# A change to a kernel

A Trainium2 kernel in raw Bass. Each change is traced through the code before it is run; then its result is given, and at the end why.

## The inputs

From the reference program:

~~~python
kernel_name = 'mk_conv_seq_d2_conv_nhwc512_r4_3c9ce2'
~~~

The reference program's inputs, by name, type and shape:

~~~text
x: float32 [4, 32, 32, 128]
L0_conv_attn_mask: float32 [16, 64, 64]
L0_conv_norm1_g: float32 [128]
L0_conv_norm1_b: float32 [128]
L0_conv_qkv_w: float32 [384, 128]
L0_conv_qkv_b: float32 [384]
L0_conv_proj_w: float32 [128, 128]
L0_conv_proj_b: float32 [128]
L0_conv_norm2_g: float32 [128]
L0_conv_norm2_b: float32 [128]
L0_conv_fc1_w: float32 [1024, 128]
L0_conv_fc1_b: float32 [1024]
L0_conv_fc2_w: float32 [128, 512]
L0_conv_fc2_b: float32 [128]
L1_conv_Wq: float32 [128, 16]
L1_conv_bq: float32 [16]
L1_conv_Wk: float32 [128, 16]
L1_conv_bk: float32 [16]
L1_conv_Wv: float32 [128, 128]
L1_conv_bv: float32 [128]
L1_conv_gamma: float32 [1]
~~~

## The kernel

This version passes the check below. Parts that the changes do not touch are left out, as marked.

~~~python
from contextlib import ExitStack
import concourse.bass as bass
import numpy as np
from concourse import mybir
F32 = mybir.dt.float32
F16 = mybir.dt.float16
BF16 = mybir.dt.bfloat16
ALU = mybir.AluOpType
ACT = mybir.ActivationFunctionType
AX = mybir.AxisListType
B, H, W, DIM = 4, 32, 32, 128
WIN, SHIFT = 8, 4
HEADS, HD = 16, 8
NWIN = (H // WIN) * (W // WIN)
WTOK = WIN * WIN
PAIRS = NWIN * B // 2
TOK = B * H * W
CHUNK = 512
CHUNKS = TOK // CHUNK
TPC = CHUNK // 128
HIDDEN = 4 * DIM
HBLK = HIDDEN // 128
CQK = DIM // 8
NB = H * W
BT = NB // 128
EPS = 1e-5
WSCALE = 64.0
MSCALE = 256.0
RSCALE = 1024.0
ROWS = 32
HP = HEADS // 2
MAXROW = 3 * HD
def at(start, size):
    return bass.ds(start, size)
def build(nc, t):
    ctx = ExitStack()
    with ctx:
        def sb(name, shape, dt=F32):
            return ctx.enter_context(nc.sbuf_tensor(name, shape, dt))
        def sem(name):
            return ctx.enter_context(nc.semaphore(name))
# ... lines 42 to 91 left out
        mask_f = until_mlp.enter_context(nc.sbuf_tensor("mask_f", [128, 2, NWIN, WTOK], F32))
        mask16 = until_mlp.enter_context(nc.sbuf_tensor("mask16", [128, 3, 2, NWIN, WTOK], BF16))
        xn_all = until_mlp.enter_context(nc.sbuf_tensor("xn_all", [128, PAIRS, 2, 128], F16))
        v_hi = until_mlp.enter_context(nc.sbuf_tensor("v_hi", [128, 2, HP, 2, 2, HD + 1], F16))
        v_lo = until_mlp.enter_context(nc.sbuf_tensor("v_lo", [128, 2, HP, 2, 2, HD + 1], F16))
        q_rows = until_mlp.enter_context(nc.sbuf_tensor("q_rows", [128, 2, HEADS, ROWS], F16))
        k_rows = until_mlp.enter_context(nc.sbuf_tensor("k_rows", [128, 2, HEADS, ROWS], F16))
        k_t = until_mlp.enter_context(nc.sbuf_tensor("k_t", [128, 2, 4, 4, 128], F16))
        ps = ctx.enter_context(nc.psum_tensor("ps", [128, 8, 512], F32))
# ... lines 101 to 162 left out
        def wait(eng, s, value):
            if not isinstance(value, int) or value > 0:
                eng.wait_ge(s, value)
        block = ctx.enter_context(nc.Block())
        REST = ((fc1_w, "fc1_w"), (fc1_b, "fc1_b"), (fc2_w, "fc2_w"), (ident, "ident"), (proj_b, "proj_b"),
                (cols, "cols"), (fg_w, "fg_w"), (fg_b, "fg_b"), (wv, "wv"), (ones, "ones"))
        REST_LOADS = 16 * len(REST)
# ... lines 170 to 192 left out
        AT_BANK, PRJ_BANK, YT_BANK, OUT_BANK = 4, 5, 0, 7
        GATE_BANK, UP_BANK = (1, 2), (3, 6)
        def in_range(c, lag):
            return not isinstance(c, int) or 0 <= c - lag < CHUNKS
        def mlp_pool(pool):
            def rstd_of(c, u):
# ... lines 199 to 206 left out
            def low_of_a(c, u):
                pool.wait_ge(a_hi, c + 1)
                wait(pool, a_turned, c - 1)
                pool.tensor_tensor(al[:, u].rearrange("p t d -> p (t d)"),
                                   a_all[:, at(c * TPC, TPC)].rearrange("p t e h d -> p (t e h d)"),
                                   ah[:, u].rearrange("p t d -> p (t d)"), ALU.subtract).then_inc(a_lo, 1)
            def low_of_y(c, u):
                pool.wait_ge(l2_hi, c + 1)
                wait(pool, l2_turned, c - 1)
                pool.tensor_tensor(yl[:, u, :], yn[:, u, :], yh[:, u, :], ALU.subtract).then_inc(l2_lo, 1)
            def residual(c, u):
                pool.wait_ge(rest_loaded, REST_LOADS)
                wait(pool, x1_ready, c - 1)
                pool.tensor_tensor(xb[:, u], x_all[:, at(c * TPC, TPC)],
                                   proj_b[:].unsqueeze(1).broadcast_to([128, TPC, DIM]), ALU.add).then_inc(xb_ready, 1)
            def body(c, u):
                if in_range(c, 0):
                    rstd_of(c, u)
                if in_range(c, -1):
                    low_of_a(c + 1, 1 - u)
                if in_range(c, 0):
                    low_of_y(c, u)
                if in_range(c, -1):
                    residual(c + 1, 1 - u)
# ... lines 231 to 243 left out
            def pads():
                pool.wait_ge(xb_ready, 3)
                for k, (rows, value) in enumerate(((f_rows[64:128], 0.0), (g_rows[64:128], 0.0), (mh[:], 0.0),
                                                   (g_rows[64:65], MSCALE), (g_rows[96:97], 1.0))):
                    wait(pool, pads_set, k)
                    pool.memset(rows, value).then_inc(pads_set, 1)
                pool.wait_ge(pads_set, 5)
            return body, early, pads
        def mlp_pe(pe):
            def fc1(b, v, k):
                if k == 0:
                    pe.wait_ge(l2_ready, b + 1)
                for block_, bank, done, used in ((HBLK + k, GATE_BANK[k % 2], gate_done, silu_done),
                                                 (k, UP_BANK[k % 2], up_done, h_done)):
                    wait(pe, used, b * HBLK + k - 1)
                    for n, (ws, ys) in enumerate(((0, 0), (1, 0), (0, 1))):
                        last = pe.matmul(ps[:, bank, :], fc1_w16[:, ws, 128 * block_:128 * block_ + 128],
                                         y_t[:, v, ys, :], start=(n == 0), stop=(n == 2))
                    last.then_inc(done, 1)
            def fc2(b, k):
                if k == 0:
                    wait(pe, x2_done, b)
                pe.wait_ge(h_done, b * HBLK + k + 1)
                pe.matmul(ps[:, OUT_BANK, :], fc2_ws[:, k, :], hid[:, k % 2, :], start=(k == 0), stop=False,
                          skip_group_check=True).then_inc(h_used, 1)
            def project(c, u):
                pe.wait_ge(at_ready, c + 1)
                wait(pe, x1_ready, c)
                for k in range(TPC):
                    for n, (xs, ws) in enumerate(((0, 0), (0, 1), (1, 0))):
                        last = pe.matmul(ps[:, PRJ_BANK, 128 * k:128 * k + 128], a_t[:, u, k, xs, :],
                                         proj_w16[:, ws, :], start=(k == 0 and n == 0), stop=(n == 2),
                                         skip_group_check=True)
                last.then_inc(prj_done, 1)
            def turn_a_waits(c):
                pe.wait_ge(a_lo, c + 1)
                wait(pe, at_ready, c)
            def turn_a(u):
                out = ps[:, AT_BANK, :].bitcast(F16).rearrange("p (t s q) -> p t s q", t=TPC, s=2)
                for s, src in enumerate((ah, al)):
                    for k in range(TPC):
                        for e in range(2):
                            for r in range(2):
                                rows = slice(64 * r, 64 * r + 64)
                                last = pe.transpose(out[rows, k, s, 64 * e:64 * e + 64],
                                                    src[rows, u, k, 64 * e:64 * e + 64], ident16[rows, rows])
                last.then_inc(a_turned, 1)
            def turn_y(c, u):
                pe.wait_ge(l2_lo, c + 1)
                wait(pe, l2_ready, c)
                out = ps[:, YT_BANK, :].bitcast(F16).rearrange("p (s t q) -> p s t q", s=2, t=TPC)
                for s, src in enumerate((yh, yl)):
                    for k in range(TPC):
                        last = pe.transpose(out[:, s, k, :], src[:, u, 128 * k:128 * k + 128], ident16[:])
                last.then_inc(l2_turned, 1)
            def body(c, u):
                v = 1 - u
                if in_range(c, 0):
                    project(c, u)
                if in_range(c, 1):
                    for k in range(HBLK):
                        fc1(c - 1, v, k)
                        if 1 <= k < HBLK - 1:
                            fc2(c - 1, k - 1)
                if in_range(c, -1):
                    turn_a_waits(c + 1)
                if in_range(c, 1):
                    fc2(c - 1, HBLK - 2)
                if in_range(c, -1):
                    turn_a(v)
                if in_range(c, 0):
                    turn_y(c, u)
                if in_range(c, 1):
                    fc2(c - 1, HBLK - 1)
                    for k in range(TPC):
                        last = pe.matmul(ps[:, OUT_BANK, 128 * k:128 * k + 128], x1[:, v, k, :], ident[:],
                                         start=False, stop=True, skip_group_check=True)
                    last.then_inc(mlp_done, 1)
            def early(left):
# ... lines 323 to 332 left out
                if left == 0:
                    turn_y(0, 0)
                    turn_a_waits(1)
                    turn_a(1)
            return body, early
        def mlp_dve(dve):
            def hidden(b, k):
# ... lines 340 to 357 left out
            def statistics(c, u):
                dve.wait_ge(l2_stats, c * 2 + 1)
                dve.memset(wait_here[:], 0.0)
                for k in range(TPC):
                    last = dve.bn_aggr(mv2[:, u, k, :], stats2[:, u, k, :])
                last.then_inc(l2_stats, 1)
# ... lines 364 to 370 left out
            def turned_a(c, u):
                dve.wait_ge(a_turned, c + 1)
                wait(dve, prj_done, c - 1)
                dve.tensor_copy(a_t[:, u].rearrange("p t s q -> p (t s q)"), ps[:, AT_BANK, :].bitcast(F16))\
                    .then_inc(at_ready, 1)
            def turned_y(c, u):
                dve.wait_ge(l2_turned, c + 1)
                dve.tensor_copy(y_t[:, u].rearrange("p s q -> p (s q)"), ps[:, YT_BANK, :].bitcast(F16))\
                    .then_inc(l2_ready, 1)
            def body(c, u):
                if in_range(c, 0):
                    residual_sum(c, u)
                if in_range(c, 1):
                    hidden(c - 1, 0)
                if in_range(c, 0):
                    statistics(c, u)
                if in_range(c, 1):
                    hidden(c - 1, 1)
                if in_range(c, 0):
                    normalise(c, u)
                if in_range(c, 1):
                    hidden(c - 1, 2)
                    hidden(c - 1, 3)
                if in_range(c, -1):
                    turned_a(c + 1, 1 - u)
                if in_range(c, 0):
                    turned_y(c, u)
            def early(left):
# ... lines 399 to 412 left out
                if left == 0:
                    turned_y(0, 0)
                    turned_a(1, 1)
            return body, early
        def mlp_act(act):
            def gate(b, k):
                act.wait_ge(gate_done, b * HBLK + k + 1)
                wait(act, h_done, b * HBLK + k - 1)
                act.activation(sg[:, k % 2, :], ps[:, GATE_BANK[k % 2], :], ACT.Silu,
                               bias=fc1_bias[:, HBLK + k:HBLK + k + 1], scale=1.0 / WSCALE).then_inc(silu_done, 1)
            def high_of_a(c, u):
                act.wait_ge(norm_done, min(c * TPC + TPC, PAIRS) if isinstance(c, int) else PAIRS)
                wait(act, a_turned, c - 1)
                wait(act, a_lo, c - 1)
# ... lines 427 to 429 left out
            def high_of_y(c, u):
                act.wait_ge(l2_norm, c + 1)
                wait(act, l2_turned, c - 1)
                act.activation(yh[:, u, :], yn[:, u, :], ACT.Copy).then_inc(l2_hi, 1)
            def body(c, u):
                if in_range(c, 2):
                    act.wait_ge(mlp_done, c - 1)
                    act.activation(x2_all[:, :, at(c * 2 - 4, 2), :],
                                   ps[:, OUT_BANK, :].rearrange("p (w b q) -> p b w q", w=2, b=B),
                                   ACT.Identity, bias=cols[:, 0:1], scale=1.0).then_inc(x2_done, 1)
                if in_range(c, 1):
                    gate(c - 1, 0)
                    gate(c - 1, 1)
                if in_range(c, -1):
                    high_of_a(c + 1, 1 - u)
                if in_range(c, 1):
                    gate(c - 1, 2)
                if in_range(c, 0):
                    high_of_y(c, u)
                if in_range(c, 1):
                    gate(c - 1, 3)
            def early(left):
# ... lines 452 to 460 left out
                if left == 1:
                    high_of_a(1, 1)
                    high_of_y(0, 0)
                    act.activation(fc2_ws[:].rearrange("p k d -> p (k d)"), fc2_w[:].rearrange("p k d -> p (k d)"),
                                   ACT.Copy, scale=1.0 / WSCALE).then_inc(fc2_w_ready, 1)
            return body, early
        with ExitStack() as st:
            def tmp(name, shape, dt=F32):
                return st.enter_context(nc.sbuf_tensor(name, shape, dt))
# ... lines 470 to 496 left out
            FIRST, LAST = -2, PAIRS + 2
            LOOP_FROM, LOOP_TO = 4, PAIRS - 2
            EARLY = 3
            def nothing(c):
                pass
# ... lines 502 to 511 left out
            def first_steps(eng, body, norm=nothing, low=nothing, turn=nothing):
                peeled(body, norm, low, turn, range(FIRST, 0))
# ... lines 514 to 521 left out
            def steps(eng, body, mlp_early, **parts):
                first_steps(eng, body, **parts)
                other_steps(eng, body, mlp_early, **parts)
            def valid(n, lag):
                return not isinstance(n, int) or 0 <= n - lag < PAIRS
            def turned_keys(copy, u, groups):
                for j in groups:
                    rows = slice(ROWS * j, ROWS * j + ROWS)
                    last = copy(k_t[rows, u, j], t1_ps[rows, 1])
                return last
            ATTN = ((sel33, "sel33"), (rope, "rope"), (identb, "identb"), (proj_w, "proj_w"))
            @block.sync
            def _(sp):
                for c in range(CHUNKS):
                    sp.dma_start(x_all[:, TPC * c:TPC * c + TPC, :],
                                 t["x"][:, TPC * c:TPC * c + TPC, :]).then_inc(x_loaded[c], 16)
                for dst, name in REST:
                    sp.dma_start(dst[:], t[name]).then_inc(rest_loaded, 16)
            @block.tensor
            def _(pe):
                def ln_turn(c):
                    pe.wait_ge(ln_lo, c + 1)
                    wait(pe, ln_ready, c)
                    out = ps[:, PV_BANK, :].bitcast(F16).rearrange("p (t s q) -> p t s q", s=2, t=TPC)
                    for s, src in enumerate((xh, xl)):
                        for k in range(TPC):
                            last = pe.transpose(out[:, k, s, :], src[:, c % 2, 128 * k:128 * k + 128], ident16[:])
# ... lines 549 to 561 left out
                def project(out, i, cols):
                    for n, (xs, ws) in enumerate(((0, 0), (0, 1), (1, 0))):
                        pe.matmul(out, xn_all[:, at(i, 1), xs, :].rearrange("p a q -> p (a q)"),
                                  qkv_w16[:, ws, cols], start=(n == 0), stop=False, skip_group_check=True)
                    return pe.matmul(out, sel33[:], qkv_b16[:, cols], start=False, stop=True,
                                     skip_group_check=True)
                def scores(bank, left, right, w, side, parts):
                    for part in range(parts):
                        for b in range(2):
                            mm = mask16[:, part, side, at(w, 1), :].broadcast_to([128, 8, WTOK])
                            pe.matmul(ps[:, bank + b, :].rearrange("p (h k) -> p h k", h=8), identb[:], mm,
                                      start=(part == 0), stop=False, skip_group_check=True)
                    for h in range(HEADS):
                        for e in range(2):
                            last = pe.matmul(
                                ps[64 * e:64 * e + 64, bank + h // 8, WTOK * (h % 8):WTOK * (h % 8) + WTOK],
                                left(h, e), right(h, e), start=False, stop=True, skip_group_check=True)
                    return last
                def turn(out, rows):
                    for c in range(4):
                        last = pe.transpose(out[:, c, :], rows[:, 4 * c:4 * c + 4, :].rearrange("p h r -> p (h r)"),
                                            ident16[:])
                    return last
                def body(n, it, u, parts):
                    v = 1 - u
                    def queries(buf, par):
                        return lambda h, e: buf[:, par, h // 4, 64 * e:64 * e + 64]
                    def keys(par):
                        return lambda h, e: k_t[:, par, h % 4, h // 4, 64 * e:64 * e + 64]
                    if valid(n, -2):
                        wait(pe, rope_done, n + 2)
                        pe.wait_ge(ln_ready, (n + 2) // TPC + 1 if isinstance(n, int) and n < LOOP_FROM else CHUNKS)
                        project(qkv_ps[:, 0:2 * DIM], n + 2, slice(0, 2 * DIM)).then_inc(qk_done, 1)
                    if valid(n, 0):
                        wait(pe, kd_ready, n + 1)
                        wait(pe, ka_ready, n + 1)
                        wait(pe, max_done, n)
                        scores(S_BANK, queries(q_t, u), keys(u), it, 0, parts).then_inc(s_done, 1)
                    if valid(n, 1):
                        wait(pe, q2_ready, n)
                        wait(pe, exp_done, n - 1)
                        scores(ST_BANK, keys(v), queries(q_t2, v), it if u else it - 1, 1, parts).then_inc(st_done, 1)
                    if valid(n, -1):
                        wait(pe, lo_done, n + 2)
                        wait(pe, kd_ready, n + 1)
                        wait(pe, ka_ready, n + 1)
                        turn(t1_ps[:, 0], q_rows[:, v])
                        turn(t1_ps[:, 1], k_rows[:, v]).then_inc(t1_done, 1)
                    if valid(n, 3):
                        wait(pe, plo_done, n - 2)
                        wait(pe, norm_done, n - 3)
                        pe.wait_ge(ln_ready, CHUNKS)
                        for hp in range(HP):
                            out = pv_ps[:, hp].rearrange("p e r d -> p (e r d)")
                            for k, (p, w) in enumerate(((p_hi, v_hi), (p_hi, v_lo), (p_lo, v_hi))):
                                last = pe.matmul(out, p[:, v, 2 * hp:2 * hp + 2, :].rearrange("p h q -> p (h q)"),
                                                 w[:, v, hp].rearrange("p e r d -> p (e r d)"),
                                                 start=(k == 0 and hp == 0), stop=(k == 2), skip_group_check=True)
                        last.then_inc(pv_done, 1)
                    if valid(n, 1):
                        wait(pe, vlo_done, n - 1)
                        wait(pe, q2_ready, n)
                        project(v_ps, n - 1, slice(2 * DIM, 3 * DIM)).then_inc(v_done, 1)
                    if valid(n, 0):
                        wait(pe, mlo_done, n + 1)
                        wait(pe, q2_ready, n)
                        turn(t2_ps, q_rows[:, u]).then_inc(t2_done, 1)
# ... lines 629 to 638 left out
            def _(dve):
                for rows in (k_t, q_rows, k_rows):
                    dve.memset(rows[:].bitcast(F32), 0.0).then_inc(rows_set, 1)
                dve.wait_ge(rows_set, 3)
                dve.memset(k_rows[:, :, :, MAXROW:MAXROW + 2], MSCALE).then_inc(rows_set, 1)
# ... lines 644 to 690 left out
                def body(n, it, u):
                    v = 1 - u
                    if valid(n, -2):
                        dve.wait_ge(qk_done, n + 3)
                        wait(dve, r_done, n + 1)
                        x = qkv_ps[:, 0:2 * DIM].rearrange("p (a h d) -> p a h d", a=2, h=HEADS)
                        for dst, k in ((ta, 0), (tb, 1)):
                            last = dve.tensor_tensor(dst[:, u], x,
                                                     rope[:, k].unsqueeze(2).broadcast_to([128, 2, HEADS, HD]), ALU.mult)
                        last.then_inc(rope_done, 1)
                    if valid(n, 0):
                        dve.wait_ge(s_done, n + 1)
                        dve.tensor_reduce(mx[:, u, :], ps[:, S_BANK:S_BANK + 2, :].rearrange("p b (h k) -> p (b h) k", h=8),
                                          AX.X, ALU.max).then_inc(max_done, 1)
                        dve.wait_ge(max_done, n + 1)
                        hi = q_rows[:, u, :, MAXROW]
                        lo = q_rows[:, u, :, MAXROW + 1]
                        dve.tensor_scalar(hi, mx[:, u, :], -1.0 / MSCALE, None, ALU.mult).then_inc(mhi_done, 1)
                        dve.wait_ge(mhi_done, n + 1)
                        dve.scalar_tensor_tensor(out=lo, in0=mx[:, u, :], scalar=-1.0 / MSCALE, in1=hi,
                                                 op0=ALU.mult, op1=ALU.subtract).then_inc(mlo_done, 1)
                    if valid(n, 2):
                        dve.wait_ge(vhi_done, n - 1)
                        for e in range(2):
                            rows = slice(64 * e, 64 * e + 64)
                            last = dve.tensor_tensor(
                                v_lo[rows, u, :, e, :, 0:HD], v_ps[rows, :].rearrange("p (h r d) -> p h r d", r=2, d=HD),
                                v_hi[rows, u, :, e, :, 0:HD], ALU.subtract)
                        last.then_inc(vlo_done, 1)
                    if valid(n, -1):
                        dve.wait_ge(t1_done, n + 2)
                        dve.tensor_copy(q_t[:, v], t1_ps[:, 0]).then_inc(qt_ready, 1)
                        turned_keys(dve.tensor_copy, v, (0, 1)).then_inc(kd_ready, 1)
                    if valid(n, 3):
                        i = n - 3
                        dve.wait_ge(pv_done, n - 2)
                        for r in range(2):
                            rows = slice(64 * r, 64 * r + 64)
                            last = dve.reciprocal(rec[rows, v], pv_ps[rows, :, :, r, HD])
                        last.then_inc(rec_done, 1)
                        dve.wait_ge(rec_done, n - 2)
                        for r in range(2):
                            rows = slice(64 * r, 64 * r + 64)
                            last = dve.tensor_tensor(
                                a_all[rows, at(i, 1)].rearrange("p a e h d -> p h (a e) d"),
                                pv_ps[rows, :, :, r, 0:HD],
                                rec[rows, v].unsqueeze(3).broadcast_to([64, HP, 2, HD]), ALU.mult)
                        last.then_inc(norm_done, 1)
                steps(dve, body, mlp_dve(dve)[1], norm=norm)
            @block.scalar
            def _(act):
# ... lines 742 to 748 left out
                def copy(out, in_):
                    return act.activation(out, in_, ACT.Copy)
                def ln_hi_of(c):
                    act.wait_ge(ln_norm, c + 1)
                    if c >= 2:
                        act.wait_ge(ln_turned, c - 1)
                        act.wait_ge(ln_lo, c - 1)
                    copy(xh[:, c % 2, :], xn[:, c % 2, :]).then_inc(ln_hi, 1)
                def ln_turned_of(c):
                    act.wait_ge(ln_turned, c + 1)
                    copy(xn_all[:, TPC * c:TPC * c + TPC].rearrange("p t s q -> p (t s q)"),
                         ps[:, PV_BANK, :].bitcast(F16)).then_inc(ln_ready, 1)
# ... lines 761 to 783 left out
                def body(n, it, u):
                    v = 1 - u
                    if valid(n, 1):
                        act.wait_ge(st_done, n)
                        wait(act, plo_done, n - 2)
                        act.activation(e_buf[:, v], ps[:, ST_BANK:ST_BANK + 2, :].rearrange("p b (h q) -> p (b h) q", h=8),
                                       ACT.Exp).then_inc(exp_done, 1)
                    if valid(n, -1):
                        act.wait_ge(qt_ready, n + 2)
                        turned_keys(copy, v, (2, 3)).then_inc(ka_ready, 1)
                    if valid(n, 0):
                        act.wait_ge(t2_done, n + 1)
                        copy(q_t2[:, u], t2_ps).then_inc(q2_ready, 1)
                    if valid(n, 1):
                        act.wait_ge(v_done, n)
                        wait(act, pv_done, n - 2)
                        for e in range(2):
                            rows = slice(64 * e, 64 * e + 64)
                            last = copy(v_hi[rows, v, :, e, :, 0:HD],
                                        v_ps[rows, :].rearrange("p (h r d) -> p h r d", r=2, d=HD))
                        last.then_inc(vhi_done, 1)
                    if valid(n, -2):
                        act.wait_ge(r_done, n + 3)
                        copy(q_rows[:, u, :, 0:16].rearrange("p h (r d) -> p h r d", r=2),
                             rot[:, u, 0].unsqueeze(2).broadcast_to([128, HEADS, 2, HD]))
                        copy(k_rows[:, u].rearrange("p h (r d) -> p h r d", d=HD)[:, :, 0:3:2, :],
                             rot[:, u, 1].unsqueeze(2).broadcast_to([128, HEADS, 2, HD])).then_inc(hi_done, 1)
                    if valid(n, 1):
                        act.wait_ge(exp_done, n)
                        wait(act, pv_done, n - 2)
                        copy(p_hi[:, v], e_buf[:, v]).then_inc(phi_done, 1)
                steps(act, body, mlp_act(act)[1], norm=ln_hi_of, turn=ln_turned_of)
            @block.gpsimd
            def _(pool):
                for k, (part, value) in enumerate(((v_hi[:], 0.0), (v_lo[:], 0.0),
                                                   (v_hi[0:64, :, :, 0, :, HD:HD + 1], WSCALE),
                                                   (v_hi[64:128, :, :, 1, :, HD:HD + 1], WSCALE))):
# ... lines 821 to 833 left out
                def ln_lo_of(c):
                    pool.wait_ge(ln_hi, c + 1)
                    if c >= 2:
                        pool.wait_ge(ln_turned, c - 1)
                    pool.tensor_tensor(xl[:, c % 2, :], xn[:, c % 2, :], xh[:, c % 2, :], ALU.subtract)\
                        .then_inc(ln_lo, 1)
# ... lines 840 to 869 left out
                def body(n, it, u):
                    v = 1 - u
                    if valid(n, -1):
                        pool.wait_ge(hi_done, n + 2)
                        pool.tensor_tensor(q_rows[:, v, :, 16:24], rot[:, v, 0], q_rows[:, v, :, 0:8], ALU.subtract)
                        pool.memset(q_rows[:, v, :, MAXROW:MAXROW + 2], 0.0)
                        pool.tensor_tensor(k_rows[:, v, :, 8:16], rot[:, v, 1], k_rows[:, v, :, 0:8], ALU.subtract)\
                            .then_inc(lo_done, 1)
                    if valid(n, -2):
                        pool.wait_ge(rope_done, n + 3)
                        wait(pool, hi_done, n + 1)
                        pool.tensor_tensor(
                            rot[:, u].rearrange("p a h (s d) -> p (a h) s d", s=2),
                            ta[:, u].rearrange("p a h (s d) -> p (a h) s d", s=2),
                            tb[:, u].rearrange("p a h (s d) -> p (a h) s d", s=2)[:, :, ::-1, :], ALU.add)\
                            .then_inc(r_done, 1)
                    if valid(n, 2):
                        pool.wait_ge(phi_done, n - 1)
                        pool.tensor_tensor(p_lo[:, u], e_buf[:, u], p_hi[:, u], ALU.subtract).then_inc(plo_done, 1)
                steps(pool, body, mlp_pool(pool)[1], norm=norm, low=ln_lo_of)
        until_mlp.close()
        x2_all = sb("x2_all", [128, B, NWIN, WTOK])
        sg = sb("sg", [128, 2, CHUNK])
        hid = sb("hid", [128, 2, CHUNK])
        f_rows = sb("f_rows", [128, 2, NB], F16)
        g_rows = sb("g_rows", [128, 2, NB], F16)
        mh = sb("mh", [128, BT, 64], F16)
        def mlp_steps(eng, body, pads=lambda: None):
            body(1, 1)
            pads()
            with eng.Fori(1, CHUNKS // 2 - 1) as it:
                for u in range(2):
                    body(it * 2 + u, u)
            for c in range(CHUNKS - 2, CHUNKS + 2):
                body(c, c % 2)
        @block.gpsimd
        def _(pool):
            body, early, pads = mlp_pool(pool)
            mlp_steps(pool, body, pads)
        @block.tensor
        def _(pe):
            body, early = mlp_pe(pe)
            pe.wait_ge(fc1_w_lo, 1)
            pe.wait_ge(fc2_w_ready, 1)
            pe.wait_ge(fc1_b_ready, 2)
            mlp_steps(pe, body)
        @block.vector
        def _(dve):
            body, early = mlp_dve(dve)
            mlp_steps(dve, body)
        @block.scalar
        def _(act):
            body, early = mlp_act(act)
            act.wait_ge(fc1_b_ready, 2)
            mlp_steps(act, body)
        xg_done = sem("xg_done")
        fg_done = sem("fg_done")
        fg_hi = sem("fg_hi")
        fg_ready = sem("fg_ready")
        v4_done = sem("v4_done")
        v4_ready = sem("v4_ready")
        s4_done = sem("s4_done")
        max4_done = sem("max4_done")
        mh_tmp = sem("mh_tmp")
        mh_ready = sem("mh_ready")
        mq_ready = sem("mq_ready")
        mt_done = sem("mt_done")
        mrow_ready = sem("mrow_ready")
        st4_done = sem("st4_done")
        exp4_done = sem("exp4_done")
        eh_done = sem("eh_done")
        el_done = sem("el_done")
        v4_lo = sem("v4_lo")
        sum4_done = sem("sum4_done")
        pv4_done = sem("pv4_done")
        rrow_ready = sem("rrow_ready")
        rec4_done = sem("rec4_done")
        r_turned = sem("r_turned")
        div_done = sem("div_done")
        o_ready = sem("o_ready")
        stored = [sem(f"stored{u}") for u in range(2)]
        E_BUFS, H_BUFS = 4, 3
        VSCALE = 16.0
        with ExitStack() as st:
            def tmp(name, shape, dt=F32):
                return st.enter_context(nc.sbuf_tensor(name, shape, dt))
            xg = tmp("xg", [128, 2, NB])
            gbv = tmp("gbv", [128, 1])
            fg_bm = tmp("fg_bm", [64, 2])
            fgh = tmp("fgh", [64, 2, NB], F16)
            val = tmp("val", [128, 2, 2, BT, DIM], F16)
            mx = tmp("mx4", [128, BT])
            mq = tmp("mq", [128, BT])
            e4 = tmp("e4", [128, E_BUFS, NB])
            eh = tmp("eh", [128, H_BUFS, NB], F16)
            el = tmp("el", [128, H_BUFS, NB], F16)
            e_sum = tmp("e_sum", [128, 2, NB], F16)
            den = tmp("den", [128, 2, BT])
            r_rows = tmp("r_rows", [128, NB])
            gamma_s = tmp("gamma_s", [128, 1])
            rec4 = tmp("rec4", [128, BT])
            rh = tmp("rh", [128, 2, 2, BT], F16)
            o4 = tmp("o4", [128, 2, 512])
            ob = tmp("ob", [128, 2, NB])
            LAG = 2
            S4, AUX, ST4, PV4 = 0, 6, 2, 4
            S_PAIR = (S4, AUX)
            S_FIRST = (S4, PV4, AUX, ST4)
            def two(bank, rows=slice(0, 128)):
                return ps[rows, bank:bank + 2, :].rearrange("p a b -> p (a b)")
            def low_weights(eng, key):
                wait(eng, pv4_done, key - H_BUFS + 1)
                eng.tensor_tensor(el[:, key % H_BUFS, :], e4[:, key % E_BUFS, :], eh[:, key % H_BUFS, :],
                                  ALU.subtract).then_inc(el_done, 1)
            def output(eng, b, half, u, k):
                eng.wait_ge(xg_done, b + 1)
                eng.wait_ge(stored[u], half * 32 + 32)
                eng.wait_ge(div_done, b * 2 + k + 1)
                eng.tensor_tensor(ob[:, u, 512 * k:512 * k + 512], o4[:, k, :], xg[:, u, 512 * k:512 * k + 512],
                                  ALU.add).then_inc(o_ready, 1)
            def st_bank(n, nxt):
                return ST4 if nxt else (ST4, AUX)[n % 2]
            def s_bank(n, cur):
                return S_PAIR[n % 2] if cur else S_FIRST[n % 4]
            def steps(eng, body):
                for b in range(-1, B):
                    body(b, b // 2, b % 2, b >= 0, b + 1 < B)
            @block.tensor
            def _(pe):
                pe.wait_ge(pads_set, 5)
                pe.wait_ge(x2_done, CHUNKS)
                def tokens(b, first, count):
                    return x2_all[:, b].rearrange("p w q -> p (w q)")[:, first:first + count]
                def out4(b, u, m):
                    pe.wait_ge(el_done, b * BT + m + 1)
                    if m == 0:
                        wait(pe, div_done, b * 2)
                    for n, (part, weights) in enumerate(((0, eh), (1, eh), (0, el))):
                        for k in range(2):
                            last = pe.matmul(ps[:, PV4 + k, :], val[:, u, part, m, :],
                                             weights[:, (b * BT + m) % H_BUFS, 512 * k:512 * k + 512],
                                             start=(m == 0 and n == 0), stop=(m == BT - 1 and n == 2),
                                             skip_group_check=True)
                    last.then_inc(pv4_done, 1)
                def project_fg(k, bank, b):
                    for n in range(2):
                        last = pe.matmul(ps[0:64, bank + n, :], fg_w[:, k, :], tokens(b, 512 * n, 512),
                                         start=True, stop=True)
                    last.then_inc(fg_done, 1)
                def body(b, half, u, cur, nxt):
                    v = 1 - u
                    if nxt:
                        wait(pe, sum4_done, b * BT + BT - 1)
                        project_fg(0, S4, b + 1)
                    if cur:
                        pe.wait_ge(mh_ready, b * BT + BT)
                        pe.wait_ge(sum4_done, b * BT + BT)
                        for n in range(BT):
                            last = pe.matmul(ps[64:128, S4 + n // 4, 128 * (n % 4):128 * (n % 4) + 128], mh[:, n, :],
                                             ident16[:], start=(n % 4 == 0), stop=True, skip_group_check=True)
                        last.then_inc(mt_done, 1)
                    if nxt:
                        wait(pe, rrow_ready, b)
                        if b == 0:
                            pe.wait_ge(sum4_done, BT)
                        project_fg(1, ST4, b + 1)
                        wait(pe, sum4_done, b * BT + BT)
                        for n in range(BT):
                            last = pe.matmul(ps[:, AUX + n // 4, 128 * (n % 4):128 * (n % 4) + 128],
                                             tokens(b + 1, 128 * n, 128), wv[:], start=(n % 4 == 0), stop=True,
                                             skip_group_check=True)
                        last.then_inc(v4_done, 1)
                        pe.wait_ge(fg_ready, b * 2 + 4)
                    for n in range(BT):
                        if cur:
                            if n == 0:
                                pe.wait_ge(mrow_ready, b + 1)
                            wait(pe, exp4_done, b * BT + n - (0 if nxt or n == 0 else 1))
                            for k in range(2):
                                last = pe.matmul(ps[:, st_bank(n, nxt) + k, :], g_rows[:, u, 128 * n:128 * n + 128],
                                                 f_rows[:, u, 512 * k:512 * k + 512], start=True, stop=True)
                            last.then_inc(st4_done, 1)
                            if n >= LAG:
                                out4(b, u, n - LAG)
                        if nxt:
                            if n == 0:
                                pe.wait_ge(fg_ready, b * 2 + 4)
                            ahead = 2 if cur else 4
                            if s_bank(n, cur) == AUX and n < ahead:
                                pe.wait_ge(v4_lo, b + 2)
                            if n >= ahead:
                                pe.wait_ge(sum4_done, b * BT + BT + n - ahead + 1)
                            for m in range(2):
                                last = pe.matmul(ps[:, s_bank(n, cur) + m, :], f_rows[0:64, v, 128 * n:128 * n + 128],
                                                 g_rows[0:64, v, 512 * m:512 * m + 512], start=True, stop=True)
                            last.then_inc(s4_done, 1)
                    if cur:
                        for m in range(BT - LAG, BT - 1):
                            out4(b, u, m)
                        pe.wait_ge(rec4_done, b * 3 + 3)
                        pe.wait_ge(exp4_done, b * BT + BT)
                        for n in range(BT):
                            for k in range(2):
                                last = pe.matmul(ps[:, ST4 + n // 4, 128 * (n % 4):128 * (n % 4) + 128],
                                                 rh[:, u, k, n:n + 1].broadcast_to([128, 128]), ident16[:],
                                                 start=(n % 4 == 0 and k == 0), stop=(k == 1), skip_group_check=True)
                        last.then_inc(r_turned, 1)
                        out4(b, u, BT - 1)
                steps(pe, body)
            @block.vector
            def _(dve):
                dve.wait_ge(pads_set, 5)
                dve.tensor_tensor(gbv[:], cols[:, 1:2], cols[:, 2:3], ALU.mult).then_inc(pads_set, 1)
                dve.tensor_scalar(gamma_s[:], cols[:, 1:2], 1.0 / (RSCALE * VSCALE), None, ALU.mult).then_inc(pads_set, 1)
                dve.tensor_tensor(fg_bm[:], fg_b[:, 0:2], fg_b[:, 2:4], ALU.mult).then_inc(pads_set, 1)
                dve.wait_ge(pads_set, 8)
                def maximum_hi(tile, n):
                    dve.wait_ge(max4_done, tile + 1)
                    dve.tensor_scalar(mh[:, n, 0:1], mx[:, n:n + 1], 1.0 / MSCALE, None, ALU.mult).then_inc(mh_tmp, 1)
                def maximum_lo(tile, n):
                    dve.wait_ge(mh_tmp, tile + 1)
                    dve.scalar_tensor_tensor(out=mh[:, n, 32:33], in0=mh[:, n, 0:1], scalar=-MSCALE,
                                             in1=mx[:, n:n + 1], op0=ALU.mult, op1=ALU.add).then_inc(mh_ready, 1)
                def maximum_sum(tile, n):
                    dve.wait_ge(mh_ready, tile + 1)
                    dve.scalar_tensor_tensor(out=mq[:, n:n + 1], in0=mh[:, n, 0:1], scalar=MSCALE,
                                             in1=mh[:, n, 32:33], op0=ALU.mult, op1=ALU.add).then_inc(mq_ready, 1)
                def body(b, half, u, cur, nxt):
                    v = 1 - u
                    if cur:
                        dve.wait_ge(mt_done, b + 1)
                        dve.tensor_copy(f_rows[64:128, u, :], two(S4, slice(64, 128))).then_inc(mrow_ready, 1)
                    if nxt:
                        for k, (rows, bank) in enumerate(((f_rows, S4), (g_rows, ST4))):
                            dve.wait_ge(fg_hi, b * 2 + k + 3)
                            dve.scalar_tensor_tensor(out=rows[0:64, v, :], in0=two(bank, slice(0, 64)),
                                                     scalar=fg_b[:, k:k + 1], in1=fgh[:, k, :], op0=ALU.add,
                                                     op1=ALU.subtract).then_inc(fg_ready, 1)
                        dve.wait_ge(v4_ready, b + 2)
                        dve.scalar_tensor_tensor(out=val[:, v, 1].rearrange("p n d -> p (n d)"), in0=two(AUX),
                                                 scalar=VSCALE, in1=val[:, v, 0].rearrange("p n d -> p (n d)"),
                                                 op0=ALU.mult, op1=ALU.subtract).then_inc(v4_lo, 1)
                    for n in range(BT):
                        if cur:
                            key = b * BT + n
                            dve.wait_ge(exp4_done, key + 1)
                            wait(dve, pv4_done, key - H_BUFS + 1)
                            dve.tensor_copy(eh[:, key % H_BUFS, :], e4[:, n % E_BUFS, :]).then_inc(eh_done, 1)
                            if not nxt:
                                dve.wait_ge(eh_done, key + 1)
                                if n == 0:
                                    dve.wait_ge(el_done, key)
                                low_weights(dve, key)
                        if nxt:
                            tile = b * BT + BT + n
                            dve.wait_ge(s4_done, tile + 1)
                            dve.tensor_reduce(mx[:, n:n + 1], two(s_bank(n, cur)), AX.X, ALU.max, negate=True)\
                                .then_inc(max4_done, 1)
                            if not cur and n >= 1:
                                maximum_lo(tile - 1, n - 1)
                            maximum_hi(tile, n)
                            if not cur and n >= 1:
                                maximum_sum(tile - 1, n - 1)
                            if cur or n == BT - 1:
                                maximum_lo(tile, n)
                                maximum_sum(tile, n)
                    if cur:
                        dve.wait_ge(rrow_ready, b + 1)
                        wait(dve, o_ready, b * 2)
                        dve.wait_ge(pv4_done, b * BT + BT)
                        for k in range(2):
                            dve.tensor_tensor(o4[:, k, :], ps[:, PV4 + k, :], r_rows[:, 512 * k:512 * k + 512], ALU.mult)\
                                .then_inc(div_done, 1)
                            if not nxt:
                                output(dve, b, half, u, k)
                    if nxt:
                        dve.wait_ge(sum4_done, b * BT + 2 * BT)
                        dve.reciprocal(rec4[:], den[:, v, :]).then_inc(rec4_done, 1)
                        dve.wait_ge(rec4_done, b * 3 + 4)
                        dve.tensor_scalar(rh[:, v, 0, :], rec4[:], RSCALE, None, ALU.mult).then_inc(rec4_done, 1)
                        dve.wait_ge(rec4_done, b * 3 + 5)
                        dve.scalar_tensor_tensor(out=rh[:, v, 1, :], in0=rec4[:], scalar=RSCALE, in1=rh[:, v, 0, :],
                                                 op0=ALU.mult, op1=ALU.subtract).then_inc(rec4_done, 1)
                steps(dve, body)
            @block.scalar
            def _(act):
                act.wait_ge(pads_set, 8)
                def body(b, half, u, cur, nxt):
                    v = 1 - u
                    if nxt:
                        for k, bank in enumerate((S4, ST4)):
                            act.wait_ge(fg_done, b * 2 + k + 3)
                            wait(act, fg_ready, b * 2 + 2)
                            act.activation(fgh[:, k, :], two(bank, slice(0, 64)), ACT.Identity,
                                           bias=fg_bm[:, k:k + 1], scale=fg_b[:, 2 + k:3 + k]).then_inc(fg_hi, 1)
                        act.wait_ge(v4_done, b + 2)
                        act.activation(val[:, v, 0].rearrange("p n d -> p (n d)"), two(AUX), ACT.Copy, scale=VSCALE)\
                            .then_inc(v4_ready, 1)
                    for m in range(BT + 1):
                        if cur and m < BT:
                            act.wait_ge(st4_done, b * BT + m + 1)
                            wait(act, el_done, b * BT + m - E_BUFS + 1)
                            act.activation(e4[:, m % E_BUFS, :], two(st_bank(m, nxt)), ACT.Exp).then_inc(exp4_done, 1)
                        if cur and m == 4:
                            act.activation(xg[:, u, :], x2_all[:, b].rearrange("p w q -> p (w q)"), ACT.Identity,
                                           bias=gbv[:], scale=1.0).then_inc(xg_done, 1)
                        if cur and m == BT:
                            act.wait_ge(r_turned, b + 1)
                            wait(act, div_done, b * 2)
                            act.activation(r_rows[:], two(ST4), ACT.Identity, bias=0.0, scale=gamma_s[:]).then_inc(rrow_ready, 1)
                        if nxt and m >= 1:
                            act.wait_ge(mq_ready, b * BT + BT + m)
                            wait(act, sum4_done, b * BT + BT + m - 2)
                            act.activation(e_sum[:, m % 2, :], two(s_bank(m - 1, cur)), ACT.Exp, bias=mq[:, m - 1:m],
                                           scale=1.0, accum_out=den[:, v, m - 1:m]).then_inc(sum4_done, 1)
                steps(act, body)
            @block.gpsimd
            def _(pool):
                def body(b, half, u, cur, nxt):
                    for m in range(BT):
                        if cur and nxt:
                            pool.wait_ge(eh_done, b * BT + m + 1)
                            low_weights(pool, b * BT + m)
                    if cur and nxt:
                        for k in range(2):
                            output(pool, b, half, u, k)
                steps(pool, body)
            @block.sync
            def _(sp):
                for u in range(2):
                    sp.sem_inc(stored[u], 32)
                def body(b, half, u, cur, nxt):
                    if cur:
                        for k in range(2):
                            sp.wait_ge(o_ready, b * 2 + k + 1)
                            sp.dma_start(t["out"][at(b, 1), :, 512 * k:512 * k + 512].rearrange("a p n -> (a p) n"),
                                         ob[:, u, 512 * k:512 * k + 512]).then_inc(stored[u], 16)
                steps(sp, body)
                for u in range(2):
                    sp.wait_ge(stored[u], 32 * (B // 2 + 1))
def _rope_tables():
    d1 = HD // 4
    inv = (10000.0 ** (-(np.arange(d1, dtype=np.float32) / d1))).astype(np.float32)
    pos = np.arange(WIN, dtype=np.float32)
    ang = pos[:, None] * inv
    rows = np.broadcast_to(ang[:, None, :], (WIN, WIN, d1)).reshape(WTOK, d1)
    cols = np.broadcast_to(ang[None, :, :], (WIN, WIN, d1)).reshape(WTOK, d1)
    a = np.concatenate([rows, cols], 1).astype(np.float32)
    cos, sin = np.cos(a), np.sin(a)
    c = np.concatenate([cos, cos], 1)
    s = np.concatenate([sin, -sin], 1)
    table = np.stack([c, s]) / WSCALE
    both = np.stack([table * HD ** -0.5, table], 2)
    both = np.concatenate([both, both], 1)
    return np.ascontiguousarray(both.transpose(1, 0, 2, 3)).astype(np.float32)
def kernel(**inputs):
    import concourse.bacc as bacc
    from concourse.bass_utils import run_bass_kernel_spmd
    def a(name):
        return np.asarray(inputs[name])
    def L0(name):
        return a("L0_conv_" + name)
    def L1(name):
        return a("L1_conv_" + name)
    x = np.roll(a("x"), (-SHIFT, -SHIFT), (1, 2))
    nh, nw = H // WIN, W // WIN
    x = x.reshape(B, nh, WIN, nw, WIN, DIM).transpose(1, 3, 0, 2, 4, 5).reshape(PAIRS, 2 * WTOK, DIM)
    ch = np.arange(DIM).reshape(HP, 2, HD).transpose(1, 0, 2).reshape(DIM)
    qkv_w, qkv_b = L0("qkv_w"), L0("qkv_b")
    proj = L0("proj_w")[:, ch].T
    mask = L0("attn_mask")
    both = np.stack([mask.transpose(1, 0, 2), mask.transpose(2, 0, 1)], 1)
    fc1_b = L0("fc1_b").reshape(2 * HBLK, 128).T
    zero = np.zeros(DIM, np.float32)
    lo_f = np.repeat(np.array([0, 0, 1, 1], np.float32), CQK)
    lo_g = np.repeat(np.array([0, 1, 0, 1], np.float32), CQK)
    sel = np.zeros((33, 128), np.float16)
    sel[0], sel[32] = 1, 1
    data = {
        "x": x.transpose(1, 0, 2),
        "qkv_w": qkv_w.T,
        "qkv_b": np.broadcast_to(qkv_b, (33, 3 * DIM)),
        "g1b1": np.stack([L0("norm1_g"), L0("norm1_b"), L0("norm2_g"), L0("norm2_b")], 1),
        "ident16": np.eye(128, dtype=np.float16),
        "ident": np.eye(128, dtype=np.float32),
        "sel33": sel,
        "rope": _rope_tables(),
        "mask": np.concatenate([both, both], 0),
        "identb": np.eye(128, dtype=np.float32).astype(mybir.dt.np(mybir.dt.bfloat16)),
        "proj_w": proj,
        "proj_b": np.broadcast_to(L0("proj_b"), (128, DIM)),
        "fc1_w": L0("fc1_w").T,
        "fc1_b": fc1_b,
        "fc2_w": L0("fc2_w").T.reshape(HBLK, 128, DIM).transpose(1, 0, 2),
        "cols": np.stack([L0("fc2_b"), np.broadcast_to(L1("gamma"), (DIM,)), L1("bv"), zero], 1),
        "fg_w": np.stack([np.tile(L1("Wq"), (1, 4)), np.tile(L1("Wk"), (1, 4))], 1),
        "fg_b": np.stack([np.tile(L1("bq"), 4), np.tile(L1("bk"), 4), lo_f, lo_g], 1),
        "wv": L1("Wv"),
        "ln_const": np.broadcast_to(np.array([-0.5, EPS, -1], np.float32)[:, None], (128, 3, TPC)),
        "ones": np.ones((128, 128), np.float32),
    }
    nc = bacc.Bacc("TRN2", target_bir_lowering=False, num_devices=1)
    arrays, t = {}, {}
    for name, v in data.items():
        v = np.ascontiguousarray(v)
        arrays["in_" + name] = v
        t[name] = nc.dram_tensor("in_" + name, v.shape, mybir.dt.from_np(v.dtype), kind="ExternalInput").ap()
    t["out"] = nc.dram_tensor("out", (B, DIM, NB), F32, kind="ExternalOutput").ap()
    build(nc, t)
    got = run_bass_kernel_spmd(nc, [arrays], core_ids=[0]).results[0]["out"]
    y = np.asarray(got).reshape(B, DIM, nh, nw, WIN, WIN).transpose(0, 2, 4, 3, 5, 1).reshape(B, H, W, DIM)
    return np.roll(y, (SHIFT, SHIFT), (1, 2))
~~~

## The check

Each version is built for the chip and then run in the instruction-level simulator with its race detector on. The run must end, and the outputs must be finite and agree with the reference within bounds. A version can fail by a data race, a semaphore race, a deadlock, NaN or inf, wrong values, a read of memory that it has not written, or a refusal by the build. The simulator fills memory that was never written with NaN and refuses most reads of bytes that still belong to an earlier tile.

## Change 1, to the kernel above

~~~diff
--- before.py
+++ after.py
@@ -989,6 +989,10 @@
                                   ALU.add).then_inc(o_ready, 1)
             def st_bank(n, nxt):
                 return ST4 if nxt else (ST4, AUX)[n % 2]
+            def g_bank(b):
+                return PV4 if b == 0 else ST4
+            def last_use(b, bank):
+                return BT - 4 + S_FIRST.index(bank) + 1 if b == 0 else BT - 1 + S_PAIR.index(bank)
             def s_bank(n, cur):
                 return S_PAIR[n % 2] if cur else S_FIRST[n % 4]
             def steps(eng, body):
@@ -1019,11 +1023,11 @@
                 def body(b, half, u, cur, nxt):
                     v = 1 - u
                     if nxt:
-                        wait(pe, sum4_done, b * BT + BT - 1)
+                        wait(pe, sum4_done, b * BT + last_use(b, S4))
                         project_fg(0, S4, b + 1)
                     if cur:
                         pe.wait_ge(mh_ready, b * BT + BT)
-                        pe.wait_ge(sum4_done, b * BT + BT)
+                        pe.wait_ge(sum4_done, b * BT + last_use(b, S4))
                         for n in range(BT):
                             last = pe.matmul(ps[64:128, S4 + n // 4, 128 * (n % 4):128 * (n % 4) + 128], mh[:, n, :],
                                              ident16[:], start=(n % 4 == 0), stop=True, skip_group_check=True)
@@ -1031,9 +1035,9 @@
                     if nxt:
                         wait(pe, rrow_ready, b)
                         if b == 0:
-                            pe.wait_ge(sum4_done, BT)
-                        project_fg(1, ST4, b + 1)
-                        wait(pe, sum4_done, b * BT + BT)
+                            pe.wait_ge(sum4_done, last_use(b, PV4))
+                        project_fg(1, g_bank(b), b + 1)
+                        wait(pe, sum4_done, b * BT + last_use(b, AUX))
                         for n in range(BT):
                             last = pe.matmul(ps[:, AUX + n // 4, 128 * (n % 4):128 * (n % 4) + 128],
                                              tokens(b + 1, 128 * n, 128), wv[:], start=(n % 4 == 0), stop=True,
@@ -1044,6 +1048,7 @@
                         if cur:
                             if n == 0:
                                 pe.wait_ge(mrow_ready, b + 1)
+                                pe.wait_ge(sum4_done, b * BT + BT)
                             wait(pe, exp4_done, b * BT + n - (0 if nxt or n == 0 else 1))
                             for k in range(2):
                                 last = pe.matmul(ps[:, st_bank(n, nxt) + k, :], g_rows[:, u, 128 * n:128 * n + 128],
@@ -1100,7 +1105,7 @@
                         dve.wait_ge(mt_done, b + 1)
                         dve.tensor_copy(f_rows[64:128, u, :], two(S4, slice(64, 128))).then_inc(mrow_ready, 1)
                     if nxt:
-                        for k, (rows, bank) in enumerate(((f_rows, S4), (g_rows, ST4))):
+                        for k, (rows, bank) in enumerate(((f_rows, S4), (g_rows, g_bank(b)))):
                             dve.wait_ge(fg_hi, b * 2 + k + 3)
                             dve.scalar_tensor_tensor(out=rows[0:64, v, :], in0=two(bank, slice(0, 64)),
                                                      scalar=fg_b[:, k:k + 1], in1=fgh[:, k, :], op0=ALU.add,
@@ -1157,7 +1162,7 @@
                 def body(b, half, u, cur, nxt):
                     v = 1 - u
                     if nxt:
-                        for k, bank in enumerate((S4, ST4)):
+                        for k, bank in enumerate((S4, g_bank(b))):
                             act.wait_ge(fg_done, b * 2 + k + 3)
                             wait(act, fg_ready, b * 2 + 2)
                             act.activation(fgh[:, k, :], two(bank, slice(0, 64)), ACT.Identity,
~~~

### Trace

1. Hunks in order.
 - Helpers: `g_bank(b)` gives PV4 (banks 4, 5) for b == 0, else ST4 (banks 2, 3). `last_use(b, bank)` gives a count of `sum4_done` increments.
 - PE, first projection into S4 (banks 0, 1): the wait becomes `b * BT + last_use(b, S4)`.
 - PE, transposed maxima into S4 rows 64:128: the wait drops from `b * BT + BT` to the same value.
 - PE, second projection: bank `g_bank(b)`, with the b == 0 wait now `last_use(b, PV4)`. The V projection into AUX (banks 6, 7) waits `last_use(b, AUX)`.
 - PE, n == 0 of the main loop: a new `pe.wait_ge(sum4_done, b * BT + BT)`.
 - DVE and ACT: both read the second projection from `g_bank(b)`.

2. The helper values. `steps` runs b = -1..3 as plain integers, with BT = 8. For b = 0, S_FIRST = (S4, PV4, AUX, ST4), so `last_use` gives S4 5, PV4 6, AUX 7. For other b, S_PAIR = (S4, AUX), so S4 gives 7 and AUX 8. Calls ask only for S4 and AUX outside b = 0, and PV4 only under `if b == 0`, so `.index` always finds its item. For b = -1 the values are -1 and 0, and `wait` skips both since `value > 0` fails; no earlier tile exists then.

3. Does count 5 at b = 0 free S4? Body -1 puts tiles 0..7 in banks S4, PV4, AUX, ST4, S4, PV4, AUX, ST4. ACT handles them in order, one `sum4_done` each. Tile 4 is S4's last and is the fifth increment. DVE's maximum over that tile precedes it, since ACT waits `mq_ready` for the tile and `maximum_sum` follows the `max4_done` wait. Both readers are therefore finished at 5. The same count gives PV4 tile 5 at 6 and AUX tile 6 at 7.

4. For b = 1, body 0 wrote tiles alternately to S4 and AUX with `s_bank(n, True)`. Counts 9..16 belong to tiles 0..7. S4's last is tile 6, count 15 = 8 + 7; AUX's last is tile 7, count 16 = 8 + 8. At b = 3 the maxima wait for 31, again tile 6. The thresholds fit the middle and last trips.

5. The maxima matmul at b = 0 writes S4 rows 64:128 after `sum4_done` 5 and `mh_ready` 8. ACT may be reading S4 rows 0:64 for `fgh` then. The Trainium skill's PSUM page says that different quadrants of one bank may be accessed together, and rows 0:64 and 64:128 share none. Tiles 5..7 may still be read by ACT, but those lie in banks 4..7 and 2, 3, not in 0, 1.

6. The moved projection: PE writes PV4 rows 0:64 at b = 0. ACT waits `fg_done` for `b * 2 + k + 3`, which is 4 at k = 1, and reads `two(bank, slice(0, 64))` with bank PV4. DVE waits `fg_hi` 4 and reads the same bank. All three use `g_bank(0)`. DVE has only one PSUM tensor input; `fgh` is SBUF and the scalar is a column of `fg_b`. The operands stay legal, and the two readers are in order.

7. Could `out4` overwrite PV4 before those readers end? At b = 0, m = 0, `wait(pe, div_done, 0)` is skipped, so that line does not protect it. But PE executes `pe.wait_ge(fg_ready, b * 2 + 4)` before the n loop. Body -1 supplies `fg_ready` 1 and 2, body 0 supplies 3 for S4 and 4 for PV4. The fourth increment is on DVE's PV4 read, and that read waited for ACT's. `out4` starts at n = 2, after it, with `start=(m == 0 and n == 0)` over each full bank, so the old projection is replaced rather than added.

8. ST4 at b = 0 lost its old protection: the projection wait for eight sums is now 6. The first new writer of ST4 is the score matmul at n = 0. The added `sum4_done` wait of 8 covers tile 7, ST4's last. At b = 1 the projection returns to ST4; `wait(pe, rrow_ready, b)` covers ACT's read of the turned reciprocals from body 0, itself later than the exponentials on ACT's in-order queue.

9. At b = 3, `nxt` is false, so scores use ST4 and AUX alternately. AUX last held tile 7, count 32. The wait for 32 now stands at n = 0, ahead of the n = 1 write to AUX, so lowering the maxima wait to 31 leaves it covered. ST4's earlier reciprocal read is covered by `mrow_ready` 4: DVE's body 2 waited `rrow_ready` 3 before reaching that copy.

10. Did the stronger removed wait order anything in SBUF? `mq[:, n]` is rewritten by DVE in body b after `s4_done`, while ACT reads the old value as bias. Every `s4_done` of body b ≥ 0 comes after the new n == 0 wait on PE, so all eight old reads have ended. `mh` is rewritten after `s4_done` too, which follows the maxima matmuls; the skill's TensorE page says matmuls complete in program order.

11. `f_rows[64:128, u]` is rewritten after `mt_done`. Its former readers, the score matmuls of body b - 2, precede that matmul on PE. `val[:, v, 0]` is rewritten after `v4_done`, and the `out4` reads of body b - 1 precede it on PE. `f_rows[0:64, v]` and `g_rows[0:64, v]` follow `fg_done` in the same way. None needed the removed count.

12. Is a cycle possible? The n == 0 wait needs ACT to finish body b - 1. Its last sum sits after `r_turned` and `rrow_ready`, which need PE's body b - 1 and `div_done` of the preceding output. DVE's body b - 1 needs no score from body b. ACT also reaches that sum before the projections of body b, so whenever `nxt` holds, the existing `fg_ready` wait already implies it. No backward dependency appears.

13. Is `sum4_done` a semaphore that different increments could satisfy? Only ACT increments it, one instruction at a time in strict FIFO. PE's waits in the changed lines at b = 0 run 5, 5, 6, 7, 8 and at b = 1 run 15, 15, 16, 16. An intermediate value names one particular tile.

14. The changed lines lie after the MLP, so the omitted portions do not decide these dependencies. No buffer grows. The riskiest access is the projection into PV4 at b = 0 followed by `out4`; `pe.wait_ge(fg_ready, b * 2 + 4)` closes its release, and the new `sum4_done` wait closes ST4. The forecast is a clean run with the same values.

Verdict before the run: it passes the check (chance of passing: 95 in 100).

### Result

The version passed the check.

## Why change 1 passed

A near version failed with a data race:

~~~text
PsumBankConflict: PSUM bank conflict (core 0): PE WRITE(ps) and the earlier Activation READ(ps) both use PSUM bank 0, partitions 64-95, and nothing orders them: the earlier instruction is Activation instruction #452 and engine PE is only synchronized with Activation instructions through #451.
Prior Instruction I-6016 : ACT Activation wait:S[sum4_done]>=29 out=[dt.float16@e_sum_set+1024:[[2048, 128], [1, 1024]], dt.float32@den_set+14:[[16, 128], [1, 1]]] in=[dt.float32@ps_set:[[4096, 128], [1, 1024]], dt.float32@mq_set+6:[[8, 128], [1, 1]], 1, 0] func=ActivationFunctionType.Exp  update:S[sum4_done]++1
[cut]
~~~

From that version to this one:

~~~diff
--- before.py
+++ after.py
@@ -1028,4 +1028,5 @@
                     if cur:
                         pe.wait_ge(mh_ready, b * BT + BT)
+                        pe.wait_ge(sum4_done, b * BT + last_use(b, S4))
                         for n in range(BT):
                             last = pe.matmul(ps[64:128, S4 + n // 4, 128 * (n % 4):128 * (n % 4) + 128], mh[:, n, :],
~~~

The riskiest place is the last body, b = 3. There `nxt` is false, so `wait(pe, sum4_done, b * BT + last_use(b, S4))` before `project_fg` does not run. The maxima matmuls write S4 rows 64:128, and only the same count in the `if cur` block separates them from ACT's read of S4's last tile. `last_use(3, S4)` is 7, so the wait is for 31, and tile 6 of body 2 makes that increment.

The near version lacks exactly this line. Its message shows an ACT instruction with `S[sum4_done]>=29`, `mq_set+6` and `den_set+14`. That is body 2, m = 7, tile 6 in slot v = 1, reading banks 0 and 1. PE's last earlier wait on `sum4_done`, at n = 7 of body 2, is for 16 + 8 + 7 - 2 + 1 = 30, one short, and its later `pe.wait_ge(exp4_done, b * BT + BT)` covers only the exponential into `e4` that ACT issues before this read. `mh_ready` at 32 reports DVE's work, not ACT's exponential. For b = 0..2 the projection wait already has the same value.

The deciding rule comes from the message and the skill's PSUM page: two engines on one bank and quadrant need an order. Bank 0, partitions 64-95, had none.

The trace in hindsight. Steps 4 and 9 decided it: step 4 gives "At b = 3 the maxima wait for 31, again tile 6", and step 9 covers AUX by the wait for 32 at n = 0. Recounted, 24 + 7 = 31 and 24 + 8 = 32. The trace did not say that at b = 3 this wait is the only guard of S4, because the projection wait is under `nxt`; the near version's run shows it. The pass settles for the checker the moved PV4 projection of steps 6 and 7 and the ST4 release of step 8. The quadrant split of step 5 rests on the skill page; the chip was not run. No step rested on left-out lines.

To carry over. When waits on a shared PSUM bank are lowered to the bank's own last use, recount them in the last loop trip too, where a guarded block and the wait inside it are skipped. A semaphore from one reader of the bank does not stand for the other reader, unless the signalling reader was already ordered after the other's read, by its own wait or through another engine.
